# A change to a kernel

A Trainium2 kernel in raw Bass. Each change is traced through the code before it is run; then its result is given, and at the end why.

## The inputs

From the reference program:

~~~python
kernel_name = 'mk_recurrent_d1_jaxref_r8_f6d5a3'
~~~

The reference program's inputs, by name, type and shape:

~~~text
L0_attn_x: float32 [4, 256, 512]
L0_attn_codes_attn: int32 [4, 512, 512]
L0_attn_scales_attn: float32 [4, 512, 8]
L0_attn_codes_gu: int32 [2, 1792, 512]
L0_attn_scales_gu: float32 [2, 1792, 8]
L0_attn_codes_down: int32 [512, 1792]
L0_attn_scales_down: float32 [512, 28]
L0_attn_lora_A_h: float32 [6, 16, 512]
L0_attn_lora_A_down: float32 [16, 1792]
L0_attn_lora_B_attn: float32 [4, 512, 16]
L0_attn_lora_B_gu: float32 [2, 1792, 16]
L0_attn_lora_B_down: float32 [512, 16]
L0_ffn_w1: float32 [1792, 512]
L0_ffn_mean_w1: float32 [1792, 512]
L0_ffn_w2: float32 [512, 1792]
L0_ffn_mean_w2: float32 [512, 1792]
L0_ffn_w3: float32 [1792, 512]
L0_ffn_mean_w3: float32 [1792, 512]
~~~

## The kernel

This version passes the check below. Parts that the changes do not touch are left out, as marked.

~~~python
import concourse.bass as bass
from concourse import mybir
from contextlib import ExitStack
P = 128
TOKENS, HID, INTER, RANK = 1024, 512, 1792, 16
BLOCK = 64
EPS = 1e-5
CHUNKS = INTER // P
HC = HID // P
TT = TOKENS // P
HALF = TOKENS // 2
TRIO = 3 * HID
GATE, UP, DOWN = 0, 1, 2
HI, LO = 0, 1
PASSES = [(HI, HI), (HI, LO), (LO, HI)]
FIRST = 4
UNITS = 3 * FIRST
SCAN_TILES = 5
SCAN_W, SCAN_MEAN = 5, 3
SIGN_SLOTS = 2
POOL_SCAN = [7, 8, 9, 10, 11, 12, 13, 14]
DVE_SUMS = [3, 4, 5, 6, 7, 8, 9, 10, 11, 12, 13, 14]
SUMS = SCAN_TILES + FIRST
GROUPS = [(0, 1, 2), (3, 4, 5), (6, 7, 8), (9, 10, 11), (12, 13),
          (14, 15), (16, 17, 18), (19, 20, 21), (22, 23, 24), (25, 26, 27)]
LAST = len(GROUPS) - 1
FFN_GROUPS = 5
H_SLOTS = 4
DN_SLOTS = 6
Y_SLOTS = 4
ROWS3 = 96
B0 = CHUNKS
NF4_STEP = 0.30380725860595703
NF4_START = -3.5571088790893555
NF4_RAMPS = [
    (-0.14346742630004883, 2.0353081226348877, 1.8810608386993408),
    (-0.04986381530761719, 0.6367983818054199, 0.5173912048339844),
    (-0.01675271987915039, 0.19196128845214844, 0.11900568008422852),
    (-0.008541107177734375, 0.08733153343200684, 0.03021693229675293),
    (-0.0056018829345703125, 0.048647403717041016, 0.009434223175048828),
]
UNIT_STEP = 0.3038071095943451
UNIT_START = -11.7084379196167
UNIT_RAMPS = [
    (-0.4722309112548828, 6.699328422546387, 6.191615104675293),
    (-0.16413021087646484, 2.096066474914551, 1.7030296325683594),
    (-0.05514240264892578, 0.6318511962890625, 0.39171504974365234),
    (-0.02811431884765625, 0.2874641418457031, 0.09946346282958984),
    (-0.018438339233398438, 0.16012096405029297, 0.031052589416503906),
]
RAMPS = len(NF4_RAMPS)
STAGES = ["D0", 4, 5, 6, "D1", 7, 8, 9, "D2", 10, 11, 12, "D3", 13, "X", "D4", "T", 14, 15, 16, "D5", 17, 18, 19, "D6",
          20, 21, 22, "D7", 23, 24, 25, "D8", 26, 27, "D9"]
BEFORE = dict(zip(STAGES[1:], STAGES))
SPLIT_IN = {"D0": 4, 4: 5, 5: 6, "D1": 7, 7: 8, 8: 9, "D2": 10, 10: 11, 11: 12, "D3": 13, "D4": 14, 14: 15, 15: 16,
            "D5": 17, 17: 18, 18: 19, "D6": 20, 20: 21, 21: 22, "D7": 23, 23: 24, 24: 25, "D8": 26, 26: 27}
ATTN_COUNT = {"D0": (0, 3), 4: (0, 3), 5: (0, 2), 6: (0, 4), "D1": (0, 4), 7: (0, 3), 8: (0, 2), 9: (0, 4),
              "D2": (0, 4), 10: (0, 3), 11: (0, 2), 12: (0, 4), "D3": (0, 8), 13: (0, 5)}
NF4_COUNT = {"X": (5, 0), "D4": (0, 4), "T": (0, 1), 14: (0, 3), 15: (2, 2), 16: (0, 4), "D5": (0, 3), 17: (1, 3),
             18: (2, 2), 19: (0, 4), "D6": (0, 5), 20: (0, 3), 21: (1, 3), 22: (0, 4), "D7": (0, 5), 23: (0, 3),
             24: (0, 4), 25: (0, 4), "D8": (0, 2)}
def ranges(counts):
    found, at = {}, 0
    for stage in STAGES:
        first, after = counts.get(stage, (0, 0))
        found[stage] = (range(at, at + first), range(at + first, at + first + after))
        at += first + after
    return found
ATTN_STEPS, NF4_STEPS = ranges(ATTN_COUNT), ranges(NF4_COUNT)
ATTN_SIDE = [(4, 3), ("D1", 0), (7, 0), (7, 2), (8, 0), (8, 2),
             (8, 3), (9, 2), ("D2", 2), ("D2", 5), ("D2", 7), (10, 1),
             (10, 2), (11, 0), (12, 2), ("D3", 0), ("D3", 1), ("D3", 3),
             ("D3", 4), ("D3", 5), (13, 0), (13, 1), (13, 2), (13, 3)]
SIDES = len(ATTN_SIDE)
LORA_SIDE = {}
for stage in STAGES:
    if SPLIT_IN.get(stage, 0) >= B0:
        ahead = BEFORE[stage]
        if ahead == "T":
            LORA_SIDE["D4", 6] = SPLIT_IN[stage]
        else:
            LORA_SIDE[ahead, 7 if ahead == "X" else 3 if type(ahead) is int else 6] = SPLIT_IN[stage]
def scan_on_pool(k):
    return k in POOL_SCAN
def pool_tiles(k):
    return sum(t <= k for t in POOL_SCAN)
def dve_tiles(k):
    return k + 1 - pool_tiles(k)
def dve_sums(k):
    return sum(t <= k for t in DVE_SUMS)
def act_sums(k):
    return k + 1 - dve_sums(k)
def gu_count(k, kind=UP):
    if k < FIRST:
        return FIRST * kind + k + 1
    return 2 * FIRST + k - FIRST + 1
def half_count(k, th):
    return 2 * k + th + 1
def block_kernel(nc, x, xT_in, w_in, mean_in, codes_in, scales_in, codes_attn, scale_qkv_in, scale_o_in,
                 A_qkv_in, B_qkv_in, A_o_in, B_o_in, A_gu_in, B_gu_in, A_down_in, B_down_in, out, sign_kept):
    f32, f32r = mybir.dt.float32, mybir.dt.float32r
    i8, u8 = mybir.dt.int8, mybir.dt.uint8
    ALU, ACT, AX = mybir.AluOpType, mybir.ActivationFunctionType, mybir.AxisListType
    x_v = x.rearrange("b s h -> (b s) h").rearrange("(t p) h -> p t h", p=P)
    xT_v = xT_in.rearrange("(q p) t -> p q t", p=P)
    out_v = out.rearrange("(q p) t -> p q t", p=P)
    ctx = ExitStack()
    with ctx:
        def sb(name, shape, dt=f32):
            return ctx.enter_context(nc.sbuf_tensor(name, shape, dt))
        def sem(name):
            return ctx.enter_context(nc.semaphore(name))
        ramp_bias = sb("ramp_bias", [P, 2, RAMPS])
        abs_sums = sb("abs_sums", [P, 3 * SUMS])
        abs_part = sb("abs_part", [P, 3])
        coeff = sb("coeff", [P, 3])
        scale_qkv = sb("scale_qkv", [P, 4, 3, 8])
        xT = sb("xT", [P, 2, HC, TOKENS], f32r)
        with nc.sbuf_tensor("xn", [P, TT, HID], f32) as xn:
            pass
        y = sb("y", [P, HC, TOKENS])
        with nc.sbuf_tensor("silu_gate", [P, H_SLOTS, 2, TOKENS], f32) as silu_gate:
            pass
        with nc.sbuf_tensor("A_down_raw", [P, 2 * TOKENS], f32) as A_down_raw:
            pass
        with nc.sbuf_tensor("h_slots01", [P, 2, 2, TOKENS], f32), \
                nc.sbuf_tensor("B_gu_raw", [P, 2 * TOKENS], f32) as B_gu_raw, \
                nc.sbuf_tensor("A_gu", [P, 2, HC, ROWS3], f32r) as A_gu, \
                nc.sbuf_tensor("A_gu_raw", [P, HC, ROWS3], f32) as A_gu_raw, \
                nc.sbuf_tensor("B_down_raw", [P, HID], f32) as B_down_raw:
            pass
        h = sb("h", [P, H_SLOTS, 2, TOKENS], f32r)
        gu = sb("gu", [P, 2, 2, 2, HID], f32r)
        with nc.sbuf_tensor("dn_units", [P, FIRST, 2, HID], f32), \
                nc.sbuf_tensor("junk", [P, HID], f32) as junk, \
                nc.sbuf_tensor("ident", [P, P], f32) as ident, \
                nc.sbuf_tensor("ones", [P, P], f32) as ones, \
                nc.sbuf_tensor("stats", [P, TT, 6], f32) as stats, \
                nc.sbuf_tensor("moments", [P, TT, 2], f32) as moments, \
                nc.sbuf_tensor("ln", [P, 5, TT], f32) as ln, \
                nc.sbuf_tensor("inv_std", [P, TT], f32) as inv_std, \
                nc.sbuf_tensor("scale_qkv_raw", [P, 4, 3, 8], f32) as scale_qkv_raw:
            pass
        dn = sb("dn", [P, DN_SLOTS, 2, HID], f32r)
        with nc.sbuf_tensor("base", [P, 2, TRIO], f32) as base, \
                nc.sbuf_tensor("sign", [P, 2, TRIO], i8) as sign, \
                nc.sbuf_tensor("attn_codes", [P, 2, 2, HID], u8) as attn_codes, \
                nc.sbuf_tensor("attn_acc", [P, 2, 2, HID], f32) as attn_acc, \
                nc.sbuf_tensor("attn_ramp", [P, 2, 2, HID], f32) as attn_ramp, \
                nc.sbuf_tensor("scale_o", [P, HID], f32) as scale_o:
            pass
        with nc.sbuf_tensor("acc1", [P, TRIO], f32) as acc1, \
                nc.sbuf_tensor("scale", [P, TRIO], f32) as scale, \
                nc.sbuf_tensor("codes", [P, 2, TRIO], u8) as codes, \
                nc.sbuf_tensor("acc0", [P, TRIO], f32) as acc0, \
                nc.sbuf_tensor("ramp", [P, 2, TRIO], f32) as ramp:
            pass
        with nc.sbuf_tensor("acc1_scale_codes", [P, 2 * TRIO + 2 * TRIO // 4], f32), \
                nc.sbuf_tensor("x_again", [P, HC, TOKENS], f32) as x_again:
            pass
        unit_st = sb("unit_st", [P, 9, 2, HID])
        acc = [acc0, acc1]
        with nc.sbuf_tensor("scan_w", [P, SCAN_W, 2 * HID], f32) as scan_w, \
                nc.sbuf_tensor("scan_mean", [P, SCAN_MEAN, 2 * HID], f32) as scan_mean, \
                nc.sbuf_tensor("sign_st", [P, SIGN_SLOTS, 2 * HID], i8) as sign_st:
            pass
        with nc.sbuf_tensor("attn_raw", [P, 4, HID], f32) as attn_raw, \
                nc.sbuf_tensor("MT_acc", [P, HC, HID], f32) as MT_acc:
            pass
        with nc.sbuf_tensor("y2", [P, HC, TOKENS], f32) as y2:
            pass
        MT = sb("MT", [P, 2, HC, HID], f32r)
        qk_sum = attn_raw[:, 0, :]
        with nc.sbuf_tensor("w_qkv32", [P, 2, HID], f32) as w_qkv32, \
                nc.sbuf_tensor("w_o32", [P, 2, HID], f32) as w_o32:
            pass
        with nc.sbuf_tensor("w_qkv", [P, 2, HID], f32r) as w_qkv, \
                nc.sbuf_tensor("w_o", [P, 2, HID], f32r) as w_o, \
                nc.sbuf_tensor("A_qkv", [P, HID], f32r) as A_qkv, \
                nc.sbuf_tensor("B_qkv_hi", [P, HID], f32r) as B_qkv_hi, \
                nc.sbuf_tensor("B_qkv_lo", [P, HID], f32r) as B_qkv_lo, \
                nc.sbuf_tensor("A_o", [P, HID], f32r) as A_o, \
                nc.sbuf_tensor("B_o", [P, HID], f32r) as B_o:
            pass
        B_gu = sb("B_gu", [P, 2, INTER], f32r)
        T3 = sb("T3", [P, TOKENS], f32r)
        with nc.sbuf_tensor("unit_lr", [P, 2, 2, HID], f32) as unit_lr:
            pass
        A_down = sb("A_down", [P, INTER], f32r)
        B_down = sb("B_down", [P, HID], f32r)
        with nc.sbuf_tensor("unit_end", [P, 2, HID], f32) as unit_end:
            pass
        y_part = sb("y_part", [P, Y_SLOTS, HALF])
        def unit_pair(u):
            return unit_st[:, u] if u < 9 else unit_lr[:, u - 9] if u < 11 else unit_end
        def unit_raw(u):
            return unit_pair(u)[:, 0, :]
        def unit_base(u):
            return unit_pair(u)[:, 1, :]
        def unit_split(u):
            return gu[:, (u % FIRST) // 2, u % 2] if u < 2 * FIRST else dn[:, u - 2 * FIRST]
        def gu_weight(k, kind):
            return gu[:, k // 2, k % 2] if k < FIRST else gu[:, k % 2, kind]
        def weight32(k, first, end):
            return base[:, k % 2, first:end] if k < B0 else acc[k % 2][:, first:end]
        sign_T = dn[:, 0, HI, :]
        def silu_buf(k, th):
            return silu_gate[:, k % H_SLOTS, LO, th * HALF:(th + 1) * HALF]
        def h_part(k, part, th):
            return h[:, k % H_SLOTS, part, th * HALF:(th + 1) * HALF]
        def pb(name):
            return ctx.enter_context(nc.psum_tensor(name, [P, HALF], f32))
        gate_ps = [pb("gate_ps0"), pb("gate_ps1")]
        up_ps = [pb("up_ps0"), pb("up_ps1")]
        down_ps = [pb("down_ps0"), pb("down_ps1"), pb("down_ps2")]
        side_ps = pb("side_ps")
        x_ps = [down_ps[0], down_ps[1], up_ps[0], up_ps[1], gate_ps[0], gate_ps[1], down_ps[2], side_ps]
        early_ps = [down_ps[0], down_ps[1]]
        x1_ps = [down_ps[0], down_ps[1], down_ps[2], side_ps, gate_ps[0], gate_ps[1], up_ps[0], up_ps[1]]
        x_loaded = [sem(f"x_loaded{n}") for n in range(4)]
        const_ready = sem("const_ready")
        ln_step = sem("ln_step")
        root_done = sem("root_done")
        xn_ready = sem("xn_ready")
        xT_tr = sem("xT_tr")
        xT_hi = sem("xT_hi")
        xT_lo = sem("xT_lo")
        scan_w_loaded = [sem(f"scan_w_loaded{n}") for n in range(SCAN_W)]
        scan_mean_loaded = [sem(f"scan_mean_loaded{n}") for n in range(SCAN_MEAN)]
        scan_diff = sem("scan_diff")
        scan_diff_pool = sem("scan_diff_pool")
        scan_sign = sem("scan_sign")
        scan_abs = sem("scan_abs")
        scan_abs_dve = sem("scan_abs_dve")
        sign_stored = [sem(f"sign_stored{n}") for n in range(SIGN_SLOTS)]
        unit_loaded = [sem(f"unit_loaded{u}") for u in range(UNITS)]
        unit_diff_dve = sem("unit_diff_dve")
        unit_diff_pool = sem("unit_diff_pool")
        unit_abs = sem("unit_abs")
        unit_sign = sem("unit_sign")
        unit_made = sem("unit_made")
        early_part = sem("early_part")
        early_gate = sem("early_gate")
        part_ready = sem("part_ready")
        total_ready = sem("total_ready")
        coeff_ready = sem("coeff_ready")
        base_loaded = [sem("base_loaded0"), sem("base_loaded1")]
        sign_loaded = [sem("sign_loaded0"), sem("sign_loaded1")]
        ffn_made = sem("ffn_made")
        gu_hi = sem("gu_hi")
        gu_lo = sem("gu_lo")
        dn_hi = sem("dn_hi")
        dn_lo = sem("dn_lo")
        gate_done = sem("gate_done")
        up_done = sem("up_done")
        silu_done = sem("silu_done")
        h_made = sem("h_made")
        h_hi = sem("h_hi")
        h_lo = sem("h_lo")
        down_done = sem("down_done")
        y_out = sem("y_out")
        y_added = [sem(f"y_added{n}") for n in range(Y_SLOTS)]
        y_silu = sem("y_silu")
        scales_loaded = sem("scales_loaded")
        scales_ready = sem("scales_ready")
        attn_loaded = [sem("attn_loaded0"), sem("attn_loaded1")]
        scale_o_loaded = sem("scale_o_loaded")
        attn_start = sem("attn_start")
        attn_ramped = sem("attn_ramped")
        attn_added = sem("attn_added")
        attn_scaled = sem("attn_scaled")
        attn_sum = sem("attn_sum")
        attn_hi = sem("attn_hi")
        attn_lo = sem("attn_lo")
        attn_raw_loaded = sem("attn_raw_loaded")
        attn_third = sem("attn_third")
# ... lines 277 to 313 left out
        def diff_wait(engine, k):
            if scan_on_pool(k):
                engine.wait_ge(scan_diff_pool, pool_tiles(k))
            else:
                engine.wait_ge(scan_diff, dve_tiles(k))
        def sum_wait(engine, k):
            if act_sums(k):
                engine.wait_ge(scan_abs, act_sums(k))
            if dve_sums(k):
                engine.wait_ge(scan_abs_dve, dve_sums(k))
        def scan_loaded(engine, k):
            engine.wait_ge(scan_w_loaded[k % SCAN_W], 16 * (k // SCAN_W) + 16)
            engine.wait_ge(scan_mean_loaded[k % SCAN_MEAN], 16 * (k // SCAN_MEAN) + 16)
        def tile_slice(t):
            return t % HC, slice(t // HC * HALF, (t // HC + 1) * HALF)
        @block.sync
        def _(sp):
            for n in range(4):
                sp.dma_start(xn[:, 2 * n:2 * n + 2, :], x_v[:, 2 * n:2 * n + 2, :]).then_inc(x_loaded[n], 16)
            def load_scan(k):
                kind, c = k // SCAN_TILES, FIRST + 2 * (k % SCAN_TILES)
                if k >= SCAN_MEAN:
                    diff_wait(sp, k - SCAN_MEAN)
                sp.dma_start(scan_mean[:, k % SCAN_MEAN, :].rearrange("p (c n) -> p c n", c=2),
                             mean_in[c:c + 2, :, kind, :].rearrange("c p n -> p c n")
                             ).then_inc(scan_mean_loaded[k % SCAN_MEAN], 16)
                if k >= SCAN_W:
                    sp.wait_ge(scan_sign, k - SCAN_W + 1)
# ... lines 342 to 345 left out
            def load_unit(u):
                kind, c = u // FIRST, u % FIRST
                sp.dma_start(unit_raw(u), w_in[c, :, kind, :]).then_inc(unit_loaded[u], 16)
                sp.dma_start(unit_base(u), mean_in[c, :, kind, :]).then_inc(unit_loaded[u], 16)
            def load_ffn(k):
# ... lines 351 to 356 left out
                for kind in range(3):
                    tile = SCAN_TILES * kind + (k - FIRST) // 2
                    sp.wait_ge(sign_stored[tile % SIGN_SLOTS], 16 * (tile // SIGN_SLOTS + 1))
                sp.dma_start(sign[:, k % 2, :], sign_kept[k - FIRST]).then_inc(sign_loaded[k % 2], 16)
            def load_attn(a):
# ... lines 362 to 377 left out
            def load_codes(k):
                if k < B0 + 2:
                    sp.wait_ge(ffn_made, 3 * (B0 - FIRST))
                else:
                    sp.wait_ge(nf4_ramped, RAMPS * (k - 1 - B0))
                sp.dma_start(codes[:, k % 2, :], codes_in[k - B0].rearrange("p m n -> p (m n)")
                             ).then_inc(codes_loaded[k % 2], 16)
            def load_scale(k):
                if k == B0:
                    sp.wait_ge(dn_lo, B0)
                    sp.wait_ge(gu_lo, gu_count(B0 - 1))
                else:
                    sp.wait_ge(nf4_scaled, k - B0)
                for part in range(2):
                    sp.dma_start(scale[64 * part:64 * part + 64, :],
                                 scales_in[k - B0, part:part + 1, :].to_broadcast([64, TRIO])).then_inc(scale_loaded, 16)
# ... lines 394 to 460 left out
        def _(pool):
# ... lines 462 to 495 left out
            def unit_subtract(u):
                pool.wait_ge(unit_loaded[u], 32)
                nc.gpsimd.tensor_tensor(unit_raw(u), unit_raw(u), unit_base(u), ALU.subtract
                                        ).then_inc(unit_diff_pool, 1)
            def scan_subtract(k):
                scan_loaded(pool, k)
                nc.gpsimd.tensor_tensor(scan_w[:, k % SCAN_W, :], scan_w[:, k % SCAN_W, :], scan_mean[:, k % SCAN_MEAN, :],
                                        ALU.subtract).then_inc(scan_diff_pool, 1)
            def y_add(g):
                for t in range(TT):
                    q = TT * (g - 1) + t
                    hq, sl = tile_slice(t)
                    pool.wait_ge(y_out, TT * g + t + 1)
                    pool.dma_start((y if g < FFN_GROUPS else y2)[:, hq, sl], y_part[:, q % Y_SLOTS, :], accum_op=ALU.add
                                   ).then_inc(y_added[q % Y_SLOTS], 16)
            for kind in (UP, DOWN):
                for n in range(SCAN_TILES):
                    if scan_on_pool(SCAN_TILES * kind + n):
                        scan_subtract(SCAN_TILES * kind + n)
                    if n > 0:
                        unit_subtract(FIRST * kind + n - 1)
# ... lines 517 to 535 left out
        def _(act):
# ... lines 537 to 539 left out
            def x_high(t):
                act.wait_ge(xT_tr, t + 1)
                nc.scalar.activation(xT[:, HI, :, t * P:(t + 1) * P],
                                     x_ps[t].rearrange("p (c t) -> p c t", c=HC), ACT.Copy).then_inc(xT_hi, 1)
            def scan_signs(k):
                kind, n = k // SCAN_TILES, k % SCAN_TILES
                diff_wait(act, k)
                if k >= SIGN_SLOTS:
                    act.wait_ge(sign_stored[k % SIGN_SLOTS], 16 * (k // SIGN_SLOTS))
                nc.scalar.activation(sign_st[:, k % SIGN_SLOTS, :], scan_w[:, k % SCAN_W, :], ACT.Sign
                                     ).then_inc(scan_sign, 1)
                if k not in DVE_SUMS:
                    nc.scalar.activation(scan_w[:, k % SCAN_W, :], scan_w[:, k % SCAN_W, :], ACT.Abs,
                                         accum_out=abs_sums[:, SUMS * kind + n:SUMS * kind + n + 1]).then_inc(scan_abs, 1)
                act.wait_ge(scan_sign, k + 1)
                act.dma_start(sign_kept[2 * n:2 * n + 2, :, kind * HID:(kind + 1) * HID].rearrange("c p n -> p c n"),
                              sign_st[:, k % SIGN_SLOTS, :].rearrange("p (c n) -> p c n", c=2)
                              ).then_inc(sign_stored[k % SIGN_SLOTS], 16)
            def unit_sum(u):
                kind, c = u // FIRST, u % FIRST
                column = SUMS * kind + SCAN_TILES + c
                if u < FIRST:
                    act.wait_ge(unit_diff_dve, u + 1)
                else:
                    act.wait_ge(unit_diff_pool, u - FIRST + 1)
                if u > 0:
                    act.wait_ge(unit_abs, u)
                nc.scalar.activation(junk[:, :], unit_raw(u), ACT.Abs, accum_out=abs_sums[:, column:column + 1]
                                     ).then_inc(unit_abs, 1)
            def early_high():
                act.wait_ge(unit_loaded[0], 32)
                nc.scalar.activation(gu_weight(0, GATE)[:, HI, :], unit_base(0), ACT.Copy).then_inc(gu_hi, 1)
            def early_sign():
                act.wait_ge(unit_diff_dve, 1)
                nc.scalar.activation(sign_T, unit_raw(0), ACT.Sign).then_inc(unit_sign, 1)
            def unit_signs(u):
                nc.scalar.activation(unit_raw(u), unit_raw(u), ACT.Sign).then_inc(unit_sign, 1)
            def unit_high(u):
                act.wait_ge(unit_made, u)
                if FIRST <= u < 2 * FIRST:
                    act.wait_ge(gate_done, half_count(u - FIRST, 1))
                nc.scalar.activation(unit_split(u)[:, HI, :], unit_base(u), ACT.Copy
                                     ).then_inc(gu_hi if u < 2 * FIRST else dn_hi, 1)
# ... lines 583 to 608 left out
            def silu(k, th):
                if k == 0:
                    act.wait_ge(early_gate, th + 1)
                else:
                    act.wait_ge(gate_done, half_count(k, th))
                ps = early_ps[th] if k == 0 else gate_ps[th]
                nc.scalar.activation(silu_buf(k, th), ps[:, :], ACT.Silu, scale=1.0 if k < B0 else UNIT_STEP
                                     ).then_inc(silu_done, 1)
            def h_high(k, th):
                act.wait_ge(h_made, half_count(k, th))
                nc.scalar.activation(h_part(k, HI, th), up_ps[th][:, :], ACT.Copy).then_inc(h_hi, 1)
# ... lines 620 to 632 left out
            def attn_table_high():
# ... lines 634 to 639 left out
                nc.scalar.activation(A_o[:, :], attn_raw[:, 2, :], ACT.Copy).then_inc(attn_table_hi, 1)
                for slot in range(SIGN_SLOTS):
                    act.wait_ge(sign_stored[slot], 16 * len(range(slot, 3 * SCAN_TILES, SIGN_SLOTS)))
                nc.scalar.activation(B_o[:, :], attn_raw[:, 3, :], ACT.Copy).then_inc(attn_table_hi, 1)
            def attn_step(s):
# ... lines 645 to 663 left out
                mi, at = (s - 14) // 10, (s - 14) % 10
                if at == 0 and 0 <= mi < 4:
                    act.wait_ge(side_used, 6 * mi + 1)
                    nc.scalar.activation(w_qkv[:, HI, :], w_qkv32[:, LO, :], ACT.Copy).then_inc(attn_hi, 1)
                    act.wait_ge(side_used, 6 * mi + 2)
                    nc.scalar.activation(w_o[:, HI, :], w_o32[:, LO, :], ACT.Copy).then_inc(attn_hi, 1)
            def nf4_step(s):
                n, j = s // RAMPS, s % RAMPS
                k = B0 + n
                slope, _, _ = UNIT_RAMPS[j]
                if j == 0:
                    act.wait_ge(codes_loaded[k % 2], 16 * (n // 2) + 16)
                if s < 2:
                    act.wait_ge(attn_added, 8 * RAMPS)
                    act.wait_ge(side_used, 6 * 3 + 2)
                else:
                    act.wait_ge(nf4_added, s - 1)
                nc.scalar.activation(ramp[:, s % 2, :], codes[:, k % 2, :], ACT.Relu,
                                     bias=ramp_bias[:, 1, j:j + 1], scale=slope).then_inc(nf4_ramped, 1)
            def steps(stage, part, first=0, end=None):
                for s in ATTN_STEPS[stage][part][first:end]:
                    attn_step(s)
                for s in NF4_STEPS[stage][part][first:end]:
                    nf4_step(s)
            def split(stage):
                if stage in SPLIT_IN:
                    gu_high(SPLIT_IN[stage])
                    dn_high(SPLIT_IN[stage])
            def phase(k):
                if BEFORE[k] == k - 1:
                    h_high(k - 1, 1)
                steps(k, 0)
                steps(k, 1, 0, 1)
                silu(k, 0)
                split(k)
                steps(k, 1, 1, 2)
                silu(k, 1)
                steps(k, 1, 2, 3)
                h_high(k, 0)
                steps(k, 1, 3)
            def down_stage(g):
                stage = f"D{g}"
                if type(BEFORE.get(stage, 3)) is int:
                    h_high(BEFORE.get(stage, 3), 1)
                steps(stage, 0)
                for t in range(TT):
                    y_evict(g, t)
                    if t == 1:
                        split(stage)
                    else:
                        steps(stage, 1, max(t - 1, 0), max(t, 1) if t < TT - 1 else None)
            def A_down_high():
                act.wait_ge(A_down_loaded, 16)
                act.wait_ge(dn_lo, FIRST)
                nc.scalar.activation(A_down[0:ROWS3, :], A_down_raw[0:ROWS3, 0:INTER], ACT.Copy).then_inc(A_down_hi, 1)
            def small_high():
                act.wait_ge(small_loaded, 32)
                nc.scalar.activation(B_down_raw[0:ROWS3, :], B_down_raw[0:ROWS3, :], ACT.Copy, scale=1.0 / UNIT_STEP
                                     ).then_inc(small_scaled, 1)
                nc.scalar.activation(A_gu[:, HI, :, :], A_gu_raw[:, :, :], ACT.Copy).then_inc(small_hi, 1)
                act.wait_ge(small_scaled, 1)
                nc.scalar.activation(B_down[0:ROWS3, :], B_down_raw[0:ROWS3, :], ACT.Copy).then_inc(small_hi, 1)
            def B_gu_scale(kind):
                act.wait_ge(B_gu_loaded, 16 * kind + 16)
                nc.scalar.activation(B_gu_raw[0:ROWS3, 0:INTER], B_gu_raw[0:ROWS3, 0:INTER], ACT.Copy,
                                     scale=1.0 / UNIT_STEP).then_inc(B_gu_scaled, 1)
            def B_gu_high(kind):
                act.wait_ge(B_gu_scaled, kind + 1)
                if kind == 0:
                    act.wait_ge(side_done, SIDES)
                nc.scalar.activation(B_gu[0:ROWS3, kind, :], B_gu_raw[0:ROWS3, 0:INTER], ACT.Copy).then_inc(B_gu_hi, 1)
            scan_signs(0)
            for t in range(4):
                x_high(t)
            early_high()
            scan_signs(1)
            for t in range(4, TT):
                x_high(t)
            unit_sum(0)
            early_sign()
            scan_signs(2)
            unit_sum(1)
            scan_signs(3)
            unit_sum(2)
            unit_signs(1)
            scan_signs(4)
            unit_sum(3)
            unit_signs(2)
            unit_high(1)
            unit_signs(3)
            silu(0, 0)
            scan_signs(5)
            unit_high(2)
            silu(0, 1)
            scan_signs(6)
            unit_high(3)
            silu(1, 0)
            unit_sum(4)
            scan_signs(7)
            silu(1, 1)
            unit_sum(5)
            silu(2, 0)
            scan_signs(8)
            unit_sum(6)
            unit_signs(4)
            silu(2, 1)
            scan_signs(9)
            unit_sum(7)
            unit_signs(5)
            silu(3, 0)
            unit_signs(6)
            unit_signs(7)
            scan_signs(10)
            unit_high(4)
            silu(3, 1)
            unit_high(5)
            unit_high(6)
            scan_signs(11)
            unit_high(7)
            unit_sum(8)
            h_high(0, 0)
            scan_signs(12)
            h_high(0, 1)
            unit_sum(9)
            scan_signs(13)
            h_high(1, 0)
            unit_sum(10)
            h_high(1, 1)
            scan_signs(14)
            unit_sum(11)
            for u in range(8, 12):
                unit_signs(u)
            h_high(2, 0)
            unit_high(8)
            unit_high(9)
            h_high(2, 1)
            unit_high(10)
            unit_high(11)
            h_high(3, 0)
            attn_table_high()
            for stage in STAGES[:-1]:
                if stage == "X":
                    h_high(13, 1)
                    steps("X", 0, 0, 2)
                    for t in range(TT):
                        hq, sl = tile_slice(t)
                        act.wait_ge(x1_done, HC if t < HC else TT)
                        nc.scalar.activation(xT[:, HI, hq, sl], x1_ps[t][:, :], ACT.Copy).then_inc(x1_hi, 1)
                        if t == 1:
                            small_high()
                        if t < RAMPS - 2:
                            steps("X", 0, t + 2, t + 3)
                elif stage == "T":
                    steps("T", 1)
                    for th in range(2):
                        act.wait_ge(T_done, th + 1)
                        nc.scalar.activation(T3[0:ROWS3, th * HALF:(th + 1) * HALF], up_ps[th][0:ROWS3, :], ACT.Copy
                                             ).then_inc(T_hi, 1)
                elif type(stage) is int:
                    phase(stage)
                    if stage == 11:
                        A_down_high()
                    if stage == 13:
                        for c in range(HC):
                            act.wait_ge(side_used, SIDES)
                            nc.scalar.activation(MT[:, HI, c, :], MT_acc[:, c, :], ACT.Copy).then_inc(MT_hi, 1)
                        B_gu_scale(GATE)
                        B_gu_high(GATE)
                    if stage == 16:
                        for slot in range(Y_SLOTS):
                            act.wait_ge(y_added[slot], 16 * TT * (FFN_GROUPS - 1) // Y_SLOTS)
                        for hq in range(HC):
                            nc.scalar.activation(y[:, hq, :], y[:, hq, :], ACT.Silu).then_inc(y_silu, 1)
                else:
                    down_stage(int(stage[1]))
                    if stage == "D4":
                        B_gu_scale(UP)
                        B_gu_high(UP)
            h_high(27, 1)
        @block.vector
        def _(dve):
            for which, ramps in enumerate((NF4_RAMPS, UNIT_RAMPS)):
                for j, (_, start, _) in enumerate(ramps):
                    nc.vector.memset(ramp_bias[:, which, j:j + 1], start)
            def scan_subtract(k):
                scan_loaded(dve, k)
                nc.vector.tensor_tensor(scan_w[:, k % SCAN_W, :], scan_w[:, k % SCAN_W, :], scan_mean[:, k % SCAN_MEAN, :],
                                        ALU.subtract).then_inc(scan_diff, 1)
            def scan_sum(k):
                kind, n = k // SCAN_TILES, k % SCAN_TILES
                diff_wait(dve, k)
                nc.vector.tensor_reduce(abs_sums[:, SUMS * kind + n:SUMS * kind + n + 1], scan_w[:, k % SCAN_W, :],
                                        axis=AX.X, op=ALU.add, apply_absolute_value=True).then_inc(scan_abs_dve, 1)
            def unit_subtract(u):
                dve.wait_ge(unit_loaded[u], 32)
                nc.vector.tensor_tensor(unit_raw(u), unit_raw(u), unit_base(u), ALU.subtract
                                        ).then_inc(unit_diff_dve, 1)
            for t in range(TT):
                dve.wait_ge(x_loaded[t // 2], 16)
                nc.vector.bn_stats(stats[:, t, :], xn[:, t, :]).then_inc(ln_step, 1)
            dve.wait_ge(ln_step, TT)
            for t in range(TT):
                last = nc.vector.bn_aggr(moments[:, t, :], stats[:, t, :])
            last.then_inc(xn_ready, 1)
            dve.wait_ge(xn_ready, 1)
            nc.vector.tensor_scalar(ln[:, 0, :], moments[:, :, 1], EPS, None, ALU.add).then_inc(ln_step, 1)
            scan_subtract(0)
            dve.wait_ge(root_done, 1)
            nc.vector.reciprocal(ln[:, 2, :], ln[:, 1, :]).then_inc(xn_ready, 1)
# ... lines 873 to 881 left out
            def normalise(t):
                nc.vector.tensor_scalar(xn[:, t, :], xn[:, t, :], moments[:, t, 0:1], inv_std[:, t:t + 1],
                                        ALU.subtract, ALU.mult).then_inc(xn_ready, 1)
            def x_low(t):
                dve.wait_ge(xT_hi, t + 1)
                nc.vector.tensor_tensor(xT[:, LO, :, t * P:(t + 1) * P],
                                        x_ps[t].rearrange("p (c t) -> p c t", c=HC),
                                        xT[:, HI, :, t * P:(t + 1) * P].bitcast(f32), ALU.subtract).then_inc(xT_lo, 1)
            def take_coeff(m):
                sum_wait(dve, SCAN_TILES * (m + 1) - 1)
                dve.wait_ge(unit_abs, FIRST * (m + 1))
                nc.vector.tensor_reduce(abs_part[:, m:m + 1], abs_sums[:, SUMS * m:SUMS * (m + 1)],
                                        axis=AX.X, op=ALU.add).then_inc(part_ready, 1)
                dve.wait_ge(total_ready, m + 1)
                nc.vector.tensor_scalar(coeff[:, m:m + 1], side_ps[:, m:m + 1], 1.0 / (INTER * HID), None, ALU.mult
                                        ).then_inc(coeff_ready, 1)
                dve.wait_ge(coeff_ready, m + 1)
            def unit_make(u):
                kind = u // FIRST
                dve.wait_ge(unit_sign, u + 1)
                nc.vector.scalar_tensor_tensor(unit_base(u), unit_raw(u), coeff[:, kind:kind + 1], unit_base(u),
                                               ALU.mult, ALU.add).then_inc(unit_made, 1)
            def unit_low(u):
                if u < 2 * FIRST:
                    dve.wait_ge(gu_hi, u + 1)
                else:
                    dve.wait_ge(dn_hi, u - 2 * FIRST + 1)
                nc.vector.tensor_tensor(unit_split(u)[:, LO, :], unit_base(u), unit_split(u)[:, HI, :].bitcast(f32),
                                        ALU.subtract).then_inc(gu_lo if u < 2 * FIRST else dn_lo, 1)
            def ffn_make(k):
                dve.wait_ge(base_loaded[k % 2], 16 * ((k - FIRST) // 2) + 16)
                dve.wait_ge(sign_loaded[k % 2], 16 * ((k - FIRST) // 2) + 16)
                for kind in (GATE, UP, DOWN):
                    sl = slice(kind * HID, (kind + 1) * HID)
                    nc.vector.scalar_tensor_tensor(base[:, k % 2, sl], sign[:, k % 2, sl], coeff[:, kind:kind + 1],
                                                   base[:, k % 2, sl], ALU.mult, ALU.add).then_inc(ffn_made, 1)
            def gu_low(k):
                dve.wait_ge(gu_hi, gu_count(k))
                nc.vector.tensor_tensor(gu[:, k % 2, :, LO, :], weight32(k, 0, 2 * HID).rearrange("p (m n) -> p m n", m=2),
                                        gu[:, k % 2, :, HI, :].bitcast(f32), ALU.subtract).then_inc(gu_lo, 1)
            def dn_low(k):
                dve.wait_ge(dn_hi, k + 1)
                nc.vector.tensor_tensor(dn[:, k % DN_SLOTS, LO, :], weight32(k, 2 * HID, TRIO),
                                        dn[:, k % DN_SLOTS, HI, :].bitcast(f32), ALU.subtract).then_inc(dn_lo, 1)
            def lora_add(k):
                dve.wait_ge(nf4_scaled, k - B0 + 1)
                dve.wait_ge(side_done, SIDES + k - B0 + 1)
                nc.vector.tensor_tensor(weight32(k, 2 * HID, TRIO), weight32(k, 2 * HID, TRIO), side_ps[:, :], ALU.add
                                        ).then_inc(side_used, 1)
            def h_make(k, th):
                dve.wait_ge(silu_done, half_count(k, th))
                dve.wait_ge(up_done, half_count(k, th))
                if k < B0:
                    nc.vector.tensor_tensor(up_ps[th][:, :], silu_buf(k, th), up_ps[th][:, :], ALU.mult
                                            ).then_inc(h_made, 1)
                else:
                    nc.vector.scalar_tensor_tensor(up_ps[th][:, :], up_ps[th][:, :], UNIT_STEP, silu_buf(k, th),
                                                   ALU.mult, ALU.mult).then_inc(h_made, 1)
            def h_low(k, th):
                dve.wait_ge(h_hi, half_count(k, th))
                nc.vector.tensor_tensor(h_part(k, LO, th), up_ps[th][:, :], h_part(k, HI, th).bitcast(f32),
                                        ALU.subtract).then_inc(h_lo, 1)
            def attn_blocks(t):
                return t.rearrange("p w (b n) -> p (w b) n", n=BLOCK)
# ... lines 946 to 1022 left out
            def steps(stage, part, first=0, end=None):
                for s in ATTN_STEPS[stage][part][first:end]:
                    attn_step(s)
                for s in NF4_STEPS[stage][part][first:end]:
                    nf4_step(s)
            def split(stage):
                if stage in SPLIT_IN:
                    if SPLIT_IN[stage] >= B0:
                        lora_add(SPLIT_IN[stage])
                    gu_low(SPLIT_IN[stage])
                    dn_low(SPLIT_IN[stage])
            def make(stage):
                if SPLIT_IN.get(stage, B0) < B0:
                    ffn_make(SPLIT_IN[stage])
            def phase(k):
                if BEFORE[k] == k - 1:
                    h_make(k - 1, 1)
                make(k)
                steps(k, 0)
                if BEFORE[k] == k - 1:
                    h_low(k - 1, 1)
                steps(k, 1, 0, 1)
                split(k)
                steps(k, 1, 1, 2)
                h_make(k, 0)
                steps(k, 1, 2, 3)
                h_low(k, 0)
                steps(k, 1, 3)
            def down_stage(g):
                stage = f"D{g}"
                if type(BEFORE.get(stage, 3)) is int:
                    h_make(BEFORE.get(stage, 3), 1)
                make(stage)
                steps(stage, 0)
                if type(BEFORE.get(stage, 3)) is int:
                    h_low(BEFORE.get(stage, 3), 1)
                steps(stage, 1, 0, 1)
                split(stage)
                steps(stage, 1, 1)
            def A_down_low():
                dve.wait_ge(A_down_hi, 1)
                nc.vector.tensor_tensor(A_down[32:64, :], A_down_raw[32:64, 0:INTER], A_down[32:64, :].bitcast(f32),
                                        ALU.subtract).then_inc(A_down_lo, 1)
            def small_low():
                dve.wait_ge(small_hi, 2)
                nc.vector.tensor_tensor(A_gu[:, LO, :, :], A_gu_raw[:, :, :], A_gu[:, HI, :, :].bitcast(f32), ALU.subtract
                                        ).then_inc(small_lo, 1)
                nc.vector.tensor_tensor(B_down[64:96, :], B_down_raw[64:96, :], B_down[64:96, :].bitcast(f32),
                                        ALU.subtract).then_inc(small_lo, 1)
            def B_gu_low_rows(kind):
                dve.wait_ge(B_gu_hi, kind + 1)
                nc.vector.tensor_tensor(B_gu[64:96, kind, :], B_gu_raw[64:96, 0:INTER],
                                        B_gu[64:96, kind, :].bitcast(f32), ALU.subtract).then_inc(B_gu_lo, 1)
            def early_low():
                dve.wait_ge(gu_hi, 1)
                nc.vector.tensor_tensor(gu_weight(0, GATE)[:, LO, :], unit_base(0),
                                        gu_weight(0, GATE)[:, HI, :].bitcast(f32), ALU.subtract).then_inc(gu_lo, 1)
            def early_sum(th):
                dve.wait_ge(gate_done, th + 1)
                nc.vector.tensor_scalar(silu_buf(0, th), up_ps[th][:, :], coeff[:, GATE:GATE + 1], None, ALU.mult
                                        ).then_inc(early_part, 1)
                dve.wait_ge(early_part, th + 1)
                nc.vector.tensor_tensor(early_ps[th][:, :], early_ps[th][:, :], silu_buf(0, th), ALU.add
                                        ).then_inc(early_gate, 1)
            for t in range(4):
                normalise(t)
            scan_subtract(1)
            for t in range(4, TT):
                normalise(t)
            for t in range(4):
                x_low(t)
            early_low()
            unit_subtract(0)
            for t in range(4, TT):
                x_low(t)
            scan_subtract(2)
            unit_subtract(1)
            scan_subtract(3)
            unit_subtract(2)
            scan_sum(3)
            scan_subtract(4)
            unit_subtract(3)
            scan_sum(4)
            take_coeff(GATE)
            unit_make(1)
            early_sum(0)
            unit_low(1)
            scan_subtract(5)
            unit_make(2)
            early_sum(1)
            unit_low(2)
            scan_subtract(6)
            unit_make(3)
            scan_sum(5)
            unit_low(3)
            for k in range(6, 10):
                scan_sum(k)
            take_coeff(UP)
            for u in range(4, 8):
                unit_make(u)
                if u > 4:
                    unit_low(u - 1)
            unit_low(7)
            scan_sum(10)
            h_make(0, 0)
            h_low(0, 0)
            scan_sum(11)
            h_make(0, 1)
            h_low(0, 1)
            scan_sum(12)
            h_make(1, 0)
            h_low(1, 0)
            scan_sum(13)
            h_make(1, 1)
            h_low(1, 1)
            scan_sum(14)
            take_coeff(DOWN)
            unit_make(8)
            unit_make(9)
            h_make(2, 0)
            unit_make(10)
            h_low(2, 0)
            unit_make(11)
            h_make(2, 1)
            unit_low(8)
            h_low(2, 1)
            unit_low(9)
            unit_low(10)
            h_make(3, 0)
            unit_low(11)
            h_low(3, 0)
            for stage in STAGES[:-1]:
                if stage == "X":
                    h_make(13, 1)
                    steps("X", 0, 0, 1)
                    h_low(13, 1)
                    steps("X", 0, 1, 2)
                    for t in range(TT):
                        hq, sl = tile_slice(t)
                        dve.wait_ge(x1_hi, t + 1)
                        nc.vector.tensor_tensor(xT[:, LO, hq, sl], x1_ps[t][:, :], xT[:, HI, hq, sl].bitcast(f32),
                                                ALU.subtract).then_inc(x1_lo, 1)
                        if t == 2:
                            small_low()
                        if t == 6:
                            B_gu_low_rows(GATE)
                        if t < RAMPS - 2:
                            steps("X", 0, t + 2, t + 3)
                elif stage == "T":
                    steps("T", 1)
                    for th in range(2):
                        dve.wait_ge(T_hi, th + 1)
                        sl = slice(th * HALF, (th + 1) * HALF)
                        nc.vector.tensor_tensor(T3[32:64, sl], up_ps[th][32:64, :], T3[32:64, sl].bitcast(f32),
                                                ALU.subtract).then_inc(T_lo, 1)
                elif type(stage) is int:
                    phase(stage)
                    if stage == 11:
                        A_down_low()
                    if stage == 13:
                        for c in range(HC):
                            dve.wait_ge(MT_hi, c + 1)
                            nc.vector.tensor_tensor(MT[:, LO, c, :], MT_acc[:, c, :], MT[:, HI, c, :].bitcast(f32),
                                                    ALU.subtract).then_inc(MT_lo, 1)
                else:
                    down_stage(int(stage[1]))
                    if stage == "D4":
                        B_gu_low_rows(UP)
            h_make(27, 1)
            h_low(27, 1)
            for t in range(TT):
                hq, sl = tile_slice(t)
                n = TT * LAST + t
                dve.wait_ge(down_done, n + 1)
                dve.wait_ge(z_ready, 2 * t + 2)
                nc.vector.scalar_tensor_tensor(y[:, hq, sl], down_ps[n % 3][:, :], UNIT_STEP, y[:, hq, sl],
                                               ALU.mult, ALU.mult).then_inc(gated, 1)
                dve.wait_ge(gated, t + 1)
                nc.vector.tensor_tensor(y[:, hq, sl], y[:, hq, sl], y2[:, hq, sl], ALU.add).then_inc(out_ready, 1)
        @block.tensor
        def _(pe):
            pe.wait_ge(const_ready, 3)
            for t in range(TT):
                pe.wait_ge(xn_ready, 6 + t + 1)
                for c in range(HC):
                    last = nc.tensor.matmul(x_ps[t][:, c * P:(c + 1) * P], xn[:, t, c * P:(c + 1) * P], ident[:],
                                            is_transpose=True, start=(c == 0), stop=(c == HC - 1))
                last.then_inc(xT_tr, 1)
            def early_mean(th):
                pe.wait_ge(gu_lo, 1)
                pe.wait_ge(xT_lo, TT // 2 * (th + 1))
                for hc in range(HC):
                    for w_part, x_part in PASSES:
                        nc.tensor.matmul(early_ps[th][:, :], gu_weight(0, GATE)[:, w_part, hc * P:(hc + 1) * P],
                                         xT[:, x_part, hc, th * HALF:(th + 1) * HALF],
                                         start=(hc == 0 and w_part == x_part == HI),
                                         stop=(hc == HC - 1 and w_part == LO))
            def early_signs(th):
                pe.wait_ge(unit_sign, 1)
                for hc in range(HC):
                    for x_part in (HI, LO):
                        last = nc.tensor.matmul(up_ps[th][:, :], sign_T[:, hc * P:(hc + 1) * P],
                                                xT[:, x_part, hc, th * HALF:(th + 1) * HALF],
                                                start=(hc == 0 and x_part == HI), stop=(hc == HC - 1 and x_part == LO))
                last.then_inc(gate_done, 1)
            def total(m):
                pe.wait_ge(part_ready, m + 1)
                nc.tensor.matmul(side_ps[:, m:m + 1], ones[:], abs_part[:, m:m + 1], start=True, stop=True
                                 ).then_inc(total_ready, 1)
# ... lines 1232 to 1277 left out
            def lora_qkv(mi):
                if mi == 0:
                    pe.wait_ge(coeff_ready, 3)
                    pe.wait_ge(attn_table_lo, 5)
                    pe.wait_ge(attn_table_hi, 4)
                else:
                    pe.wait_ge(side_used, 6 * mi)
                nc.tensor.matmul(side_ps[:, :], B_qkv_hi[:, mi * P:(mi + 1) * P], A_qkv[:, :], start=True, stop=False)
                nc.tensor.matmul(side_ps[:, :], B_qkv_lo[:, mi * P:(mi + 1) * P], A_qkv[:, :], start=False, stop=True
                                 ).then_inc(side_done, 1)
            def lora_o(mi):
                pe.wait_ge(side_used, 6 * mi + 1)
                nc.tensor.matmul(side_ps[:, :], A_o[:, mi * P:(mi + 1) * P], B_o[:, :], start=True, stop=True
                                 ).then_inc(side_done, 1)
            def fold(mi, hc):
                pe.wait_ge(attn_lo, 2 * mi + 2)
                pe.wait_ge(side_used, 6 * mi + 2 + hc)
                for a_part, b_part in PASSES:
                    last = nc.tensor.matmul(side_ps[:, :], w_qkv[:, a_part, hc * P:(hc + 1) * P], w_o[:, b_part, :],
                                            start=(a_part == b_part == HI), stop=(a_part == LO))
                last.then_inc(side_done, 1)
            def lora_down(k):
                pe.wait_ge(side_used, SIDES + k - B0)
                if k == B0:
                    pe.wait_ge(x1_lo, 4)
                    pe.wait_ge(A_down_lo, 1)
                    pe.wait_ge(small_lo, 2)
                c = k - B0
                nc.tensor.matmul(side_ps[:, :], A_down[0:ROWS3, c * P:(c + 1) * P], B_down[0:ROWS3, :],
                                 start=True, stop=True).then_inc(side_done, 1)
# ... lines 1308 to 1318 left out
            def phase(k):
                project(k, GATE, 0)
                aside(k, 0)
                project(k, GATE, 1)
                aside(k, 1)
                project(k, UP, 0)
                aside(k, 2)
                project(k, UP, 1)
                aside(k, 3)
            def down_stage(g):
                for t in range(TT):
                    down(g, t)
                    aside(f"D{g}", t)
# ... lines 1332 to 1384 left out
def kernel(**inputs):
# ... lines 1386 to 1388 left out
    def get(name):
        return np.asarray(inputs["L0_" + name])
    def project_tiles(w):
        return w.reshape(CHUNKS, P, HC, P).transpose(0, 3, 2, 1).reshape(CHUNKS, P, HID)
    def down_tiles(w):
        return w.T.reshape(CHUNKS, P, HID)
    def trio(gate, up, down):
        return np.ascontiguousarray(np.stack([project_tiles(gate), project_tiles(up), down_tiles(down)], 2))
    def project_scales(s):
        return s.reshape(CHUNKS, P, HC, 2).transpose(0, 3, 2, 1).reshape(CHUNKS, 2, HID)
    def rows_at(places, width):
        t = np.zeros((P, width), np.float32)
        for at, rows in places:
            t[at:at + rows.shape[0]] = rows
        return t
# ... lines 1404 to 1435 left out
    args = [nc.dram_tensor(name, a.shape, mybir.dt.from_np(a.dtype), kind="ExternalInput").ap()
            for name, a in arrays.items()]
    args.append(nc.dram_tensor("out", (HID, TOKENS), mybir.dt.float32, kind="ExternalOutput").ap())
    args.append(nc.dram_tensor("sign_kept", (CHUNKS - FIRST, P, TRIO), mybir.dt.int8, kind="Internal").ap())
# ... lines 1440 to 1443 left out
~~~

## The check

Each version is built for the chip and then run in the instruction-level simulator with its race detector on. The run must end, and the outputs must be finite and agree with the reference within bounds. A version can fail by a data race, a semaphore race, a deadlock, NaN or inf, wrong values, a read of memory that it has not written, or a refusal by the build. The simulator fills memory that was never written with NaN and refuses most reads of bytes that still belong to an earlier tile.

## Change 1, to the kernel above

~~~diff
--- before.py
+++ after.py
@@ -17,9 +17,9 @@
 UNITS = 3 * FIRST
 SCAN_TILES = 5
 SCAN_W, SCAN_MEAN = 5, 3
-SIGN_SLOTS = 2
-POOL_SCAN = [7, 8, 9, 10, 11, 12, 13, 14]
-DVE_SUMS = [3, 4, 5, 6, 7, 8, 9, 10, 11, 12, 13, 14]
+SIGN_SLOTS = 4
+POOL_SCAN = []
+DVE_SUMS = [3, 4, 6, 8, 9, 11, 13, 14]
 SUMS = SCAN_TILES + FIRST
 GROUPS = [(0, 1, 2), (3, 4, 5), (6, 7, 8), (9, 10, 11), (12, 13),
           (14, 15), (16, 17, 18), (19, 20, 21), (22, 23, 24), (25, 26, 27)]
@@ -746,8 +746,8 @@
             scan_signs(3)
             unit_sum(2)
             unit_signs(1)
+            unit_sum(3)
             scan_signs(4)
-            unit_sum(3)
             unit_signs(2)
             unit_high(1)
             unit_signs(3)
@@ -1113,29 +1113,35 @@
             unit_low(2)
             scan_subtract(6)
             unit_make(3)
-            scan_sum(5)
+            scan_sum(6)
             unit_low(3)
-            for k in range(6, 10):
-                scan_sum(k)
+            scan_subtract(7)
+            scan_subtract(8)
+            scan_sum(8)
+            scan_subtract(9)
+            scan_sum(9)
             take_coeff(UP)
             for u in range(4, 8):
                 unit_make(u)
                 if u > 4:
                     unit_low(u - 1)
+            scan_subtract(10)
             unit_low(7)
-            scan_sum(10)
+            scan_subtract(11)
+            scan_sum(11)
             h_make(0, 0)
+            scan_subtract(12)
             h_low(0, 0)
-            scan_sum(11)
             h_make(0, 1)
+            scan_subtract(13)
             h_low(0, 1)
-            scan_sum(12)
+            scan_sum(13)
             h_make(1, 0)
+            scan_subtract(14)
             h_low(1, 0)
-            scan_sum(13)
+            scan_sum(14)
             h_make(1, 1)
             h_low(1, 1)
-            scan_sum(14)
             take_coeff(DOWN)
             unit_make(8)
             unit_make(9)
~~~

### Trace

1. The hunks, in order.
 - Constants: `SIGN_SLOTS` goes from 2 to 4, so `sign_st` is [P, 4, 1024] int8 and there are four `sign_stored` semaphores. `POOL_SCAN` is empty, and `DVE_SUMS` is [3, 4, 6, 8, 9, 11, 13, 14].
 - ACT: `unit_sum(3)` moves ahead of `scan_signs(4)`.
 - DVE: `scan_subtract(7)` to `(14)` move to this queue, `scan_subtract(10)` after the loop over units 4 to 7. `scan_sum` stays for 6, 8, 9, 11, 13 and 14, and goes for 5, 7, 10 and 12. These touch `scan_w`, `scan_mean`, `abs_sums`, `scan_diff` and `scan_abs_dve`.

2. Helper counts. With `POOL_SCAN` empty, `pool_tiles(k)` is 0 and `dve_tiles(k)` is k+1. `diff_wait(engine, k)` is therefore always `engine.wait_ge(scan_diff, k + 1)`. `act_sums(4)` is 3 (tiles 0, 1, 2). `act_sums(9)` is 5 (0, 1, 2, 5, 7). `act_sums(14)` is 7 (adding 10 and 12). ACT runs Abs under `if k not in DVE_SUMS`, so each of the 15 tiles is summed exactly once. DVE's printed sums are 3, 4, 6, 8, 9, 11, 13, 14, which equals the list. The accounting closes.

3. Does the Pool queue still fit? The loop over `(UP, DOWN)` now skips `scan_subtract` and keeps `unit_subtract(4..7)` and `(8..11)`, each with its wait of 32 on `unit_loaded[u]`. `scan_diff_pool` has no incrementer, but `diff_wait` no longer waits on it. No fault among the printed Pool lines.

4. Does moving `unit_sum(3)` ahead of `scan_signs(4)` block ACT? It waits for `unit_diff_dve` 4 and `unit_abs` 3. DVE reaches `unit_subtract(3)` after `scan_sum(3)` and `scan_subtract(4)`. `scan_sum(3)` waits only for `scan_diff`. Tile 4 is first use of `scan_w` slot 4, and its mean slot 1 needs only `scan_diff` 2. Neither needs ACT's `scan_signs(4)`, so this move closes.

5. Space and neighbours of the wider `sign_st`, in bytes from the end of `unit_st`.
 - `scan_w` is 5·4096 = 20480 and `scan_mean` is 12288, so `sign_st` starts at 32768. It ended at 34816 and now ends at 36864.
 - On the other side, `MT` is 0 to 16384, `B_gu` to 30720 and `T3` to 34816. `unit_lr` starts at 34816, and `unit_raw(9)` is its first 2048 bytes, 34816 to 36864.
 - Slots 2 and 3 of `sign_st` are thus exactly `unit_raw(9)`.

 The layout is consistent with `attn_table_high`, which waits for every sign store before it writes `B_o` at 32768 to 34816.

6. Is the overlap harmful? Tile 14 uses slot 14 % 4 = 2. `unit_sum(9)` sits before it on ACT, but `unit_signs(9)` sits after it and would read sign bytes as unit data. It also writes over slot 2 with no wait for tile 14's store DMA. A data race and wrong values follow if the run gets that far. Earlier, `load_unit(9)` writes the same bytes that slots 2 and 3 use for tiles 2, 3, 6, 7, 10, 11. The function itself has no wait, and where sync calls it is left out, so its order against those stores cannot be stated.

7. DVE through tile 9, for stalls. `scan_sum(6)` follows `scan_subtract(6)`. For `scan_subtract(7)`, mean slot 1 needs `scan_diff` 5 and the slot 2 load needs `scan_sign` 3, both reached. Tiles 8 and 9 need `scan_diff` 6 and 7, and `scan_sign` 4 and 5, also reached. Lines 342 to 345 of `load_scan` are left out. `take_coeff(UP)` needs 5 ACT sums, the last from `scan_signs(7)`, which waits for `scan_diff` 8. It also needs `unit_abs` 8, from `unit_sum(7)` after `scan_signs(9)` (`scan_diff` 10). DVE has issued subtractions 0 to 9, so the count reaches 10. On the printed lines this point is passable.

8. The loop after it. Can DVE leave it? Its instructions in order are `unit_make(4)`, `unit_make(5)`, `unit_low(4)`, and so on.
 - `unit_make(5)` waits for `unit_sign` 6. ACT gives this through `unit_signs(5)`, before `scan_signs(10)`.
 - `unit_low(4)` runs `dve.wait_ge(gu_hi, u + 1)`, that is, `gu_hi` 5. `early_high` gives 1 and `unit_high(1)`, `(2)`, `(3)` give 4. The fifth increment is that of `unit_high(4)`.

9. Where is `unit_high(4)` on ACT? The sequence is `unit_signs(6)`, `unit_signs(7)`, `scan_signs(10)`, `unit_high(4)`, `silu(3, 1)`. `scan_signs(10)` begins with `diff_wait(act, 10)`, now `scan_diff` 11. Only DVE's `scan_subtract(k)` increments `scan_diff`, and exactly ten have been issued before the loop. The eleventh is `scan_subtract(10)`, which the diff places after the whole loop. Before the change, tile 10's subtraction was Pool's and did not wait for this DVE loop.

10. Can anything break the ring? DVE stands at `gu_hi` 5 and ACT stands at `scan_diff` 11. The other `gu_hi` increments (units 5 to 7 and the later `gu_high`) are behind the same ACT wait. The waits block each queue in program order; the Trainium skill ("PSUM — Partial Sum Buffer") calls the ScalarE and VectorE queues strict FIFO. No timing avoids it. The cycle is closed.

11. Remaining places, briefly. Sync's `load_scan(13)` waits for `diff_wait(sp, 10)` and also stalls. The later interleaving of subtractions 11 to 14 with `h_make` is never reached. `unit_signs(9)` and tile 14 of step 6 lie past the stall too.

12. Weighing. The ring between DVE's `unit_low(4)` and ACT's `scan_signs(10)` occurs on every schedule. The overlap with `unit_raw(9)` is a real second fault. Its certain collision comes after the stall, while an earlier one depends on the unseen placement of `load_unit(9)` and would be reported as a data race. The forecast is a deadlock, with a data race as the alternative.

Verdict before the run: it deadlocks (chance of passing: 2 in 100).

### Result

The version failed with a data race.

~~~text
RaceCondition: Single-core race (core 0)
WRITE(unit_lr) without proper synchronization with prior op READ(sign_st) that updates sign_stored2 to 32, but this WRITE only waited on sign_stored2 >= 16. Both are SDMA packets (numbered per (queue, engine) ring, over the whole run, in the order their producers registered them): prior is packets on HWDGE queue of Activation (qActDynamicHW) engines 0,1,2,3,4,5,6,7,8,9,10,11,12,13,14,15 (#6 on engine 0); current is packets on HWDGE queue of SP (qSPDynamicHW) engines 0,1,2,3,4,5,6,7,8,9,10,11,12,13,14,15 (#48 on engine 0): different DMA queues, and nothing but a waited semaphore orders packets  [cut]
Prior Instruction I-652 : ACT DMACopy wait:S[scan_sign]>=7 out=[dt.int8@sign_kept_set+393728:[[1536, 128], [196608, 2], [1, 512]]] in=[dt.int8@sign_st_set+2048:[[4096, 128], [512, 2], [1, 512]]] queue=qActDynamicHW mode=Copy oob_is_err=True cce_op=AluOpType.bypass single_packet=False ant_dge_precooked=True  update:S[sign_stored2]+=16
Current Instruction I-131 :  SP DMACopy out=[dt.float32@unit_lr_set:[[2048, 128], [1, 512]]] in=[dt.float32@in_w_set+197632:[[1536, 128], [1, 512]]] queue=qSPDynamicHW mode=Copy oob_is_err=True cce_op=AluOpType.bypass single_packet=False ant_dge_precooked=True  update:S[unit_loaded9]+=16
~~~

## Trying a fix

Steps 5 and 6 found this overlap. The read is tile 6's store (`scan_sign` 7), raising `sign_stored2` to 32; the write is `load_unit(9)`, ordered only after count 16. `unit_lr` must clear the four slots. Steps 8 to 10's ring needs mending too.

~~~diff
--- before.py
+++ after.py
@@ -185,9 +185,11 @@
         B_gu = sb("B_gu", [P, 2, INTER], f32r)
         T3 = sb("T3", [P, TOKENS], f32r)
-        with nc.sbuf_tensor("unit_lr", [P, 2, 2, HID], f32) as unit_lr:
+        with nc.sbuf_tensor("sign_st_end", [P, HID], f32), \
+                nc.sbuf_tensor("unit_lr", [P, 2, 2, HID], f32) as unit_lr:
             pass
         A_down = sb("A_down", [P, INTER], f32r)
         B_down = sb("B_down", [P, HID], f32r)
-        with nc.sbuf_tensor("unit_end", [P, 2, HID], f32) as unit_end:
+        with nc.sbuf_tensor("unit_lr_end", [P, HID // 2], f32), \
+                nc.sbuf_tensor("unit_end", [P, 2, HID], f32) as unit_end:
             pass
         y_part = sb("y_part", [P, Y_SLOTS, HALF])
@@ -1121,4 +1123,5 @@
             scan_subtract(9)
             scan_sum(9)
+            scan_subtract(10)
             take_coeff(UP)
             for u in range(4, 8):
@@ -1126,7 +1129,6 @@
                 if u > 4:
                     unit_low(u - 1)
-            scan_subtract(10)
+            scan_subtract(11)
             unit_low(7)
-            scan_subtract(11)
             scan_sum(11)
             h_make(0, 0)
~~~

`unit_lr` becomes 36864 to 45056 and `unit_end` 45056 to 49152, inside `y_part`'s end at 52224. ACT's `h_high(3, 1)` follows DVE's `unit_low(11)` and precedes `y_evict`, so units are dead there. Subtraction 10 now precedes `unit_low(4)`, and 11 precedes `unit_low(7)`, whose `unit_high(7)` stands behind `scan_signs(11)`: a second ring. The remaining risk is left-out waits, perhaps on `scan_diff_pool`, and the order of loads. Chance of passing: 80 in 100.

The patched version passed the check.

The pass bears out the new layout and the queue order together; neither part was tested alone, and the patched version was not run on a chip. The patch cures the race by giving the bytes apart and adds no wait. It keeps the four slots and DVE's subtractions, but 10 and 11 run earlier than the change placed them. `unit_end` now reaches into slot 2 of `y_part`. That the later writes to the moved units' bytes come late enough rests partly on lines left out: the body of `y_evict` and where sync calls its loads.

## Why change 1 failed

The rule is the message's: only a waited semaphore orders packets of different queues. The Trainium skill ("DMA: Bandwidth & Descriptors") also says that nothing orders DMAs across engines. With two slots `sign_st` ended at 34816, where `unit_lr` began, and that alone protected these lines. The fault is real on a chip: the load can replace sign bytes before they are stored (not run).

The trace in hindsight. The forecast was wrong in ranking, in steps 6 and 12. Step 5 found the exact bytes, but step 6 then said of `load_unit(9)` that "its order against those stores cannot be stated". The printed waits bound it. Before the ring of step 10, ACT waits for tile 6's store (`sign_stored[2]` 32) only behind the blocked `diff_wait` of `scan_signs(10)`. On sync, the `load_ffn` calls for chunks 4 and 5 wait for tile 10 (`sign_stored[2]` 48), which would cover tile 6's store but needs the blocked `scan_signs(10)`; the call for chunk 6 waits for tile 6 itself (32), and for tile 11, too. The printed waits of `load_scan` on `scan_sign` reach 10 at most, which shows tile 6's signs written but not its store complete. So a load issued before the ring is unordered on the printed waits, and the detector reports that before any stall.

Step 12 named an earlier collision as possible but set it aside as depending on unseen lines, and so ranked the deadlock first. The ring itself stands on the printed lines, though no run shows it. The patched version has neither it nor the second ring at `unit_low(7)`, because subtractions 10 and 11 are issued before the DVE waits that closed them.

To carry over. When a slot count enlarges a buffer in overlaid memory, add up byte ranges against every neighbour that may be live. Then ask which wait covers the completion of the last use of the bytes before they are written under the other name. If none does, and both accesses can be issued before a stall, rank that race ahead of the later deadlock.
